# The row-maximum pass over score pairs on the Vector engine, with an added fused add-and-max instruction

A Trainium2 kernel in raw Bass, reviewed for correctness before it was run.

## The reference

~~~python
import numpy as np
import jax
import jax.numpy as jnp
def _softmax(x, axis=-1):
    return jax.nn.softmax(x, axis=axis)
def _gelu(x):
    return jax.nn.gelu(x, approximate=True)
def _silu(x):
    return jax.nn.silu(x)
def _sigmoid(x):
    return jax.nn.sigmoid(x)
def _layernorm(x, axis=-1, eps=1e-05):
    m = jnp.mean(x, axis=axis, keepdims=True)
    v = jnp.var(x, axis=axis, keepdims=True)
    return (x - m) / jnp.sqrt(v + eps)
def _scatter_add(tgt, idx, src, axis=0):
    return tgt.at[idx].add(src)
def _segment_sum(src, seg, n):
    return jax.ops.segment_sum(src, seg, n)
kernel_name = 'mk_flamingo_gated_d1_seqx_r4_ab5aec'
def setup_inputs(seed: int=0):
    np.random.seed(seed)
    _w = jnp.asarray
    def _rec_inputs():
        import jax
        import jax.numpy as jnp
        _rk = jax.random.key(seed)
        x = -0.0003929 + 0.9999 * jax.random.normal(jax.random.fold_in(_rk, 1), (4, 512, 512), jnp.float32)
        _lenS = 512 - jax.random.randint(jax.random.fold_in(_rk, 7), (4,), 0, max(1, 512 // 4) + 1, jnp.int32)
        _lenS2 = 1024 - jax.random.randint(jax.random.fold_in(_rk, 8), (4,), 0, max(1, 1024 // 4) + 1, jnp.int32)
        _ctx_2048P = jax.random.normal(jax.random.fold_in(_rk, 11), (4, 16, 512), jnp.float32)
        _ctx_2048c = jax.random.dirichlet(jax.random.fold_in(_rk, 511), 0.3 * jnp.ones((16,), jnp.float32), (4, 1024))
        _ctx_2048t = jnp.einsum('bsk,bkd->bsd', _ctx_2048c, _ctx_2048P)
        _ctx_2048t = _ctx_2048t * jax.lax.rsqrt(jnp.mean(jnp.square(_ctx_2048t)) + 1e-12) * 0.953939
        ctx_2048 = -0.000514642 + 1.00011 * (_ctx_2048t + 0.3 * jax.random.normal(jax.random.fold_in(_rk, 611), (4, 1024, 512), jnp.float32))
        _g = jax.random.normal(jax.random.fold_in(_rk, 9001), (2, 1), jnp.float32)
        _g = jnp.sign(_g) * jnp.maximum(jnp.abs(_g), 1.0) + (_g == 0) * 1.0
        g_xattn = _g[0]
        g_ffn = _g[1]
        return (x, ctx_2048, g_xattn, g_ffn)
    x, ctx_2048, g_xattn, g_ffn = _rec_inputs()
    def _L0_xattn_setup():
        import jax, jax.numpy as jnp
        import numpy as np
        NUM_HEADS = 16
        def _qdq(x):
            s = jnp.maximum(jnp.max(jnp.abs(x), axis=-1, keepdims=True) / 127.0, 1e-08)
            return jnp.clip(jnp.round(x / s), -127.0, 127.0) * s
        key = jax.random.key(seed)
        ks = jax.random.split(key, 8)
        B, N, M, D = (2, 1024, 128, 512)
        w_std = 0.02
        return {'x': jax.random.normal(ks[0], (B, N, D), jnp.float32), 'cond': jax.random.normal(ks[1], (B, M, D), jnp.float32), 'wq': jax.random.normal(ks[2], (D, D), jnp.float32) * w_std, 'bq': jax.random.normal(ks[3], (D,), jnp.float32) * w_std, 'wkv': jax.random.normal(ks[4], (2 * D, D), jnp.float32) * w_std, 'bkv': jax.random.normal(ks[5], (2 * D,), jnp.float32) * w_std, 'wp': jax.random.normal(ks[6], (D, D), jnp.float32) * w_std, 'bp': jax.random.normal(ks[7], (D,), jnp.float32) * w_std}
    _L0_xattn_all = _L0_xattn_setup()
    _L0_xattn_in = {k: v for k, v in _L0_xattn_all.items() if k in ('wq', 'bq', 'wkv', 'bkv', 'wp', 'bp')}
    del _L0_xattn_all
    def _L0_ffn_setup():
        import jax, jax.numpy as jnp
        import numpy as np
        B, S, H, I = (1, 64, 512, 1536)
        def _quantized_matmul(x, w, scale):
            wq = w.astype(jnp.float8_e4m3fn).astype(x.dtype)
            y = jnp.einsum('bsi,io->bso', x, wq)
            return y * scale
        key = jax.random.key(seed)
        ks = jax.random.split(key, 7)
        return {'x': jax.random.normal(ks[0], (B, S, H), dtype=jnp.float32), 'gate_w': jax.random.normal(ks[1], (H, I), dtype=jnp.float32) * 0.02, 'up_w': jax.random.normal(ks[2], (H, I), dtype=jnp.float32) * 0.02, 'down_w': jax.random.normal(ks[3], (I, H), dtype=jnp.float32) * 0.02, 'gate_scale': jax.random.uniform(ks[4], (I,), dtype=jnp.float32, minval=0.5, maxval=1.5), 'up_scale': jax.random.uniform(ks[5], (I,), dtype=jnp.float32, minval=0.5, maxval=1.5), 'down_scale': jax.random.uniform(ks[6], (H,), dtype=jnp.float32, minval=0.5, maxval=1.5)}
    _L0_ffn_all = _L0_ffn_setup()
    _L0_ffn_in = {k: v for k, v in _L0_ffn_all.items() if k in ('gate_w', 'up_w', 'down_w', 'gate_scale', 'up_scale', 'down_scale')}
    del _L0_ffn_all
    return {'x': x, 'ctx_2048': ctx_2048, 'g_xattn': g_xattn, 'g_ffn': g_ffn, 'L0_xattn_wq': _L0_xattn_in['wq'], 'L0_xattn_bq': _L0_xattn_in['bq'], 'L0_xattn_wkv': _L0_xattn_in['wkv'], 'L0_xattn_bkv': _L0_xattn_in['bkv'], 'L0_xattn_wp': _L0_xattn_in['wp'], 'L0_xattn_bp': _L0_xattn_in['bp'], 'L0_ffn_gate_w': _L0_ffn_in['gate_w'], 'L0_ffn_up_w': _L0_ffn_in['up_w'], 'L0_ffn_down_w': _L0_ffn_in['down_w'], 'L0_ffn_gate_scale': _L0_ffn_in['gate_scale'], 'L0_ffn_up_scale': _L0_ffn_in['up_scale'], 'L0_ffn_down_scale': _L0_ffn_in['down_scale']}
def reference(x, ctx_2048, g_xattn, g_ffn, L0_xattn_wq, L0_xattn_bq, L0_xattn_wkv, L0_xattn_bkv, L0_xattn_wp, L0_xattn_bp, L0_ffn_gate_w, L0_ffn_up_w, L0_ffn_down_w, L0_ffn_gate_scale, L0_ffn_up_scale, L0_ffn_down_scale):
    import jax
    import jax.numpy as jnp
    def _L0_xattn_ref(x, cond, wq, bq, wkv, bkv, wp, bp):
        import jax, jax.numpy as jnp
        import numpy as np
        NUM_HEADS = 16
        def _qdq(x):
            s = jnp.maximum(jnp.max(jnp.abs(x), axis=-1, keepdims=True) / 127.0, 1e-08)
            return jnp.clip(jnp.round(x / s), -127.0, 127.0) * s
        B, N, C = x.shape
        M = cond.shape[1]
        H = NUM_HEADS
        Dh = C // H
        q = _qdq(x) @ _qdq(wq).T + bq
        kv = cond @ wkv.T + bkv
        k, v = jnp.split(kv, 2, axis=-1)
        q = q.reshape(B, N, H, Dh)
        k = k.reshape(B, M, H, Dh)
        v = v.reshape(B, M, H, Dh)
        scale = 1.0 / np.sqrt(Dh)
        attn = jax.nn.softmax(jnp.einsum('bnhd,bmhd->bhnm', q, k) * scale, axis=-1)
        o = jnp.einsum('bhnm,bmhd->bnhd', attn, v).reshape(B, N, C)
        out = _qdq(o) @ _qdq(wp).T + bp
        return out
    def _L0_ffn_ref(x, gate_w, up_w, down_w, gate_scale, up_scale, down_scale):
        import jax, jax.numpy as jnp
        import numpy as np
        B, S, H, I = (1, 64, 512, 1536)
        def _quantized_matmul(x, w, scale):
            wq = w.astype(jnp.float8_e4m3fn).astype(x.dtype)
            y = jnp.einsum('bsi,io->bso', x, wq)
            return y * scale
        gate = jax.nn.silu(_quantized_matmul(x, gate_w, gate_scale))
        up = _quantized_matmul(x, up_w, up_scale)
        fuse = gate * up
        return _quantized_matmul(fuse, down_w, down_scale)
    x = x + jnp.tanh(g_xattn[0]) * _L0_xattn_ref(_layernorm(x, axis=-1), ctx_2048, L0_xattn_wq, L0_xattn_bq, L0_xattn_wkv, L0_xattn_bkv, L0_xattn_wp, L0_xattn_bp)
    x = x + jnp.tanh(g_ffn[0]) * _L0_ffn_ref(_layernorm(x, axis=-1), L0_ffn_gate_w, L0_ffn_up_w, L0_ffn_down_w, L0_ffn_gate_scale, L0_ffn_up_scale, L0_ffn_down_scale)
    return x
_drawn_inputs = setup_inputs
def setup_inputs(seed=0):
    import zlib
    import numpy as np
    out = dict(_drawn_inputs(seed))
    spreads = {}
    factors = {'L0_xattn_wq': 8.0, 'L0_xattn_bq': 173.902, 'L0_xattn_bkv': 7.759, 'L0_xattn_bp': 3.729}
    for name, (base, spread) in spreads.items():
        noise = np.random.default_rng([zlib.crc32(name.encode()), seed]).standard_normal(out[name].shape)
        drawn = base * np.exp(spread * noise) if base else spread * noise
        out[name] = jnp.asarray(drawn.astype(out[name].dtype))
    for name, factor in factors.items():
        out[name] = (out[name] * factor).astype(out[name].dtype)
    return out
~~~

## The kernel before

This version passed the check below.

Parts that the change does not touch are left out, as marked.

~~~python
from contextlib import ExitStack
import numpy as np
import concourse.bass as bass
from concourse import mybir
ALU = mybir.AluOpType
ACT = mybir.ActivationFunctionType
AX = mybir.AxisListType
F32 = mybir.dt.float32
F16 = mybir.dt.float16
BF16 = mybir.dt.bfloat16
U16 = mybir.dt.uint16
P = 128
B, N, C = 4, 512, 512
M = 1024
H, DH = 16, 32
F = 1536
HG = P // DH
G = H // HG
CT, NT, MT, FT = C // P, N // P, M // P, F // P
SCALE = 1.0 / float(np.sqrt(DH))
EPS = 1e-5
ROUND = 1.5 * 2.0 ** 23
CMAX = 60000.0
FREE_RING, HEAD_RING = (0, 1, 2, 3), (0, 1, 2, 3, 4, 5)
O_BANK, DEN_BANK, QUAD, PAIR = 4, 5, 4, 6
PAIRS0 = (2, 6)
K_SEQ0 = [f"K{n}" for n in (0, 2, 4, 6, 1, 3, 5, 7)]
TURNED = ["SX"] + [f"XT{c}" for c in range(CT)]
EARLY_V = ["V0", "V1"]
A_SEQ0 = (K_SEQ0 + EARLY_V + TURNED + [f"Q{c}" for c in range(CT)]
          + [f"V{m}" for m in range(len(EARLY_V), MT)])
A_BANK = {n: HEAD_RING[k % 6] for k, n in enumerate(A_SEQ0[:-MT + len(EARLY_V)])}
A_BANK.update({f"V{m}": FREE_RING[m % 4] for m in range(len(EARLY_V), MT)})
HI_SEQ = [f"Q{c}" for c in range(CT)] + [f"K{n}" for n in range(8)]
HI_SEQ0 = [n for n in A_SEQ0 if n[0] in "QK"]
FFN_SEQ = [f"GU{i}" for i in range(2 * FT)] + [f"DOWN{t}" for t in range(NT)]
CHAIN_LAST = (["DEN"] + [f"O{t}" for t in range(NT)] + [f"OQT{c}" for c in range(CT)]
              + [f"PROJ{t}" for t in range(NT)] + [f"X2T{c}" for c in range(CT)])
CHAIN = (["V0"] + CHAIN_LAST[0:5] + ["V1", "V2", "V3"] + CHAIN_LAST[5:9] + ["V4"] + CHAIN_LAST[9:13]
         + ["V5", "V6", "V7"] + TURNED + CHAIN_LAST[13:])
WIDE = HI_SEQ + FFN_SEQ
D_SEQ, D_SEQ_LAST = CHAIN + WIDE, CHAIN_LAST + FFN_SEQ
D_BANK = {n: k % 8 for k, n in enumerate(CHAIN)}
D_BANK.update({n: FREE_RING[k % 4] for k, n in enumerate(WIDE)})
D_BANK_LAST = {n: k % 8 for k, n in enumerate(D_SEQ_LAST)}
# ... lines 46 to 56 left out
K_STEPS = {f"K{n}": [s] for n, s in zip(range(2, 8), quads(0, 0, 6))}
GU_LIST = quads(0, 6, 8) + quads(1, 0, 1) + [("S", 0, 0)] + quads(1, 1) + quads(2, 0, 1)
GU_STEPS = {f"GU{2 * i}": [s] for i, s in enumerate(GU_LIST)}
DOWN_LIST = [("S", 1, 0)] + quads(2, 1)
DOWN_STEPS = {f"DOWN{t}": DOWN_LIST[2 * t:2 * t + 2] for t in range(NT)}
UNIT_STEPS = {u: [s] for u, s in enumerate([("S", 2, 0)] + pairs(3), 1)}
# ... lines 63 to 65 left out
UNIT_LISTS = [UNIT_LIST0] + [[s for u in sorted(UNIT_STEPS) for s in UNIT_STEPS[u]]] * (B - 1)
AHEAD_UNITS = ((3, 5, 7, 18, 20) + tuple(range(22, 30)), (2, 3, 4) + tuple(range(9, 19)))
AHEAD = {**K_STEPS, **GU_STEPS, **DOWN_STEPS}
STREAM0 = [s for n in A_SEQ0 for s in STEPS0.get(n, [])] + LEAD0 + UNIT_LIST0
STREAM = [s for n in WIDE for s in AHEAD.get(n, [])] + [s for u in range(G * MT) for s in UNIT_STEPS.get(u, [])]
FULLS, FULL_AT, FREE_BEFORE, FREE_AFTER, PREVIOUS = 0, {}, {}, {}, {}
# ... lines 72 to 81 left out
REDUCES = 4 * NT
assert _frees == B * G * REDUCES
UNITS = G * MT
P_SLOTS = 8
ADDED, ADDED_LAST = (0, 2, 4, 6), (0, 1, 2, 3, 4, 5)
POOL_ADDS = (G - 1) * len(ADDED) * HG
DVE_ADDS = len(ADDED_LAST) * HG
CTX_CHUNK = 128
CHUNKS = M // CTX_CHUNK
CHUNKS_BY_GATES = (3, 6, 9)
WCH = 512
W_STEPS = 3 * (C * F // P // WCH)
W_UNITS = (1,) * 18 + (1, 0, 1, 1, 1) + (1, 1, 1, 1, 1, 1, 1, 1, 0)
WP_UNITS, WP_ROWS = (9, 10, 11, 13), (12, 14)
W_VARIANCE, W_GATES = 10, sum(W_UNITS)
DOWN_FREE = 6
STACK_DMAS = 6 * HG + 1
X_COPIES = 1 + CT
DVE_LOW = CT + 2 * CT
DVE_WQ = DVE_LOW + 14
DVE_WP = DVE_WQ
DVE_SETUP = DVE_WP + 18
# ... lines 104 to 111 left out
D_FREES = sum(map(by_dve, D_SEQ))
# ... lines 113 to 156 left out
def build(nc, ctxT, x, wq, wkvT, wp, gate_w, up_w, down_w, bqT, bkT, bv, bp, gsT, usT, ds,
          g_x, g_f, out):
    with ExitStack() as ctx:
        def sb(name, shape, dt=F32):
            return ctx.enter_context(nc.sbuf_tensor(name, shape, dt))
        def sem(name):
            return ctx.enter_context(nc.semaphore(name))
        ps = ctx.enter_context(nc.psum_tensor("ps", [P, 8, 512], F32))
        identf = sb("identf", [P, P])
        identb = sb("identb", [P, P], BF16)
        onesf = sb("onesf", [P, P])
# ... lines 168 to 188 left out
        sw_p = sb("sw_p", [P, CT])
        small = sb("small", [P, 64])
        minus = sb("minus", [P, 64], F16)
        sx_in = sb("sx_in", [P, NT])
# ... lines 193 to 205 left out
        crow = sb("crow", [HG, 2, N], F16)
        mx = sb("mx", [P, 2, NT, 2, HG])
        cm = sb("cm", [P, NT, HG])
        st6 = sb("st6", [P, NT, 6])
# ... lines 210 to 292 left out
        def _(sp):
# ... lines 294 to 296 left out
            sp.dma_start(wkst[:, :, 0:C], wkv_rows[:, :, 0:C]).then_inc(wk_in, 16)
            for half in range(2):
                cols = slice(half * 512, (half + 1) * 512)
                sp.dma_start(cst[:, :, cols], ctxT[0].rearrange("(c p) m -> p c m", p=P)[:, :, cols]
                             ).then_inc(c0_in[half], 16)
            sp.dma_start(xs[:, :, :], x[0].rearrange("(t p) c -> p t c", p=P)).then_inc(xs_in, 16)
            sp.dma_start(wst, wq.rearrange("(t p) c -> p t c", p=P)).then_inc(wq_in, 16)
# ... lines 304 to 365 left out
        def _(pool):
            nc.gpsimd.memset(identf[:, :], 0.0).then_inc(pool_setup, 1)
            nc.gpsimd.memset(esel[:, :, :], 0.0).then_inc(pool_setup, 1)
            nc.gpsimd.memset(zero[:, :], 0.0).then_inc(pool_setup, 1)
            pool.wait_ge(pool_setup, 1)
            nc.gpsimd.affine_select(out=identf[:, :], in_=identf[:, :], compare_op=ALU.not_equal, fill=1.0,
                                    base=0, pattern=[[-1, P]], channel_multiplier=1).then_inc(pool_setup, 1)
            nc.gpsimd.memset(onesf[:, :], 1.0).then_inc(pool_setup, 1)
            nc.gpsimd.memset(mhalf[:, :], -0.5).then_inc(pool_setup, 1)
            pool.wait_ge(pool_setup, 4)
            nc.gpsimd.tensor_copy(identb[:, :], identf[:, :]).then_inc(pool_setup, 1)
            def load_ctx(b, c):
                pool.dma_start(cf[:, :, :], ctxT[b].rearrange("(c p) m -> p c m", p=P)[
                    :, :, c * CTX_CHUNK:(c + 1) * CTX_CHUNK]).then_inc(ctx_in, 16)
            def split_ctx(b, c):
# ... lines 381 to 383 left out
                nc.gpsimd.tensor_tensor(ctx_hi[:, :, cols], cf[:, :, :],
                                        zero[:, 0:1].unsqueeze(2).broadcast_to([P, CT, CTX_CHUNK]),
                                        ALU.add).then_inc(ctx_hi_done, 1)
                pool.wait_ge(ctx_hi_done, n)
                nc.gpsimd.tensor_tensor(ctx_lo[:, :, cols], cf[:, :, :], ctx_hi[:, :, cols],
# ... lines 389 to 399 left out
            def round_weights(k):
                pool.wait_ge(w_magnitude, k + 1)
                nc.gpsimd.tensor_tensor(w_in[:, k % 2, :], w_in[:, k % 2, :], w_mag[:, k % 2, :],
                                        ALU.add).then_inc(w_step, 1)
                pool.wait_ge(w_step, k + 1)
                nc.gpsimd.tensor_tensor(w_steps[k][1], w_in[:, k % 2, :], w_mag[:, k % 2, :],
# ... lines 406 to 417 left out
            def residual_bias(b):
                pool.wait_ge(x_in, (b + 1) * 16)
                for t in range(NT):
                    nc.gpsimd.tensor_tensor(xres[:, t, :], xres[:, t, :], bp_bc[:, :], ALU.add).then_inc(x_biased, 1)
            def chunk(b, c):
                split_ctx(b, c)
# ... lines 424 to 444 left out
            def add_units(b):
                for u in range((G - 1) * MT):
# ... lines 447 to 453 left out
                    for j in range(HG):
# ... lines 455 to 459 left out
                        nc.gpsimd.tensor_tensor(acc[:, j, :], prob[:, i % P_SLOTS, :], other,
                                                ALU.add).then_inc(p_pool, 1)
                    if u == ADDED[2] and b < B - 1:
                        inverse_deviation(variance_of_x(b + 1))
# ... lines 464 to 485 left out
        def _(act):
            act.wait_ge(wk_in, 16)
            for c in range(CT):
                nc.scalar.copy(wkv_hi[:, c, 0:C], wkst[:, c, 0:C]).then_inc(split_hi, 1)
            for half in range(2):
                act.wait_ge(c0_in[half], 16)
                for c in range(CT):
                    cols = slice(half * 512, (half + 1) * 512)
                    nc.scalar.copy(ctx_hi[:, c, cols], cst[:, c, cols]).then_inc(split_hi, 1)
            def integer_rows(base, tiles=range(CT)):
# ... lines 496 to 508 left out
            def k_half(full, count, bank_no, n):
                ct, half = divmod(n, 2)
                act.wait_ge(full, count)
                nc.scalar.activation(khi[:, ct, half * 512:(half + 1) * 512], bank(bank_no),
                                     ACT.Identity, bias=bk_c[:, ct:ct + 1]).then_inc(a_hi, 1)
            def first_k_halves(names):
# ... lines 515 to 524 left out
            act.wait_ge(pe_setup, 1)
            for half in range(2):
                nc.scalar.copy(wqT[:, 2 * half:2 * half + 2, :], bank(6 + half, dt=BF16).rearrange(
                    "p (c n) -> p c n", c=2)).then_inc(wq_turned, 1)
            for t in range(NT):
# ... lines 530 to 540 left out
            def projection_weights(u):
                if u in WP_ROWS:
                    half = WP_ROWS.index(u)
                    integer_rows(DVE_WP, range(2 * half, 2 * half + 2))
                if ("W", 0, 0) in UNIT_STEPS0[u]:
                    act.wait_ge(pe_setup, 2)
                    for half in range(2):
                        nc.scalar.copy(wpT[:, 2 * half:2 * half + 2, :], bank(step_bank(0, ("W", 0, 0)) + half, dt=BF16).rearrange(
                            "p (c n) -> p c n", c=2)).then_inc(act_setup, 1)
                if ("W", 1, 0) in UNIT_STEPS0[u]:
# ... lines 551 to 554 left out
            for b in range(B):
# ... lines 556 to 565 left out
                                act.wait_ge(p_dve, dve_adds(b, u - 2, j + 1))
                        s = (u * HG + j) % P_SLOTS
                        act.wait_ge(s_full, pair_count(b, u, j))
                        nc.scalar.activation(prob[:, s:s + 2, :], ps[:, score_bank(b, j):score_bank(b, j) + 2, :], ACT.Exp,
                                             scale=SCALE).then_inc(exp_done, 1)
                    if t == 0 and g > 0:
                        act.wait_ge(o_full, b * G + g)
                        nc.scalar.copy(oT[:, g - 1, :], bank(O_BANK)).then_inc(o_out, 1)
                    if b == 0:
                        projection_weights(u)
                act.wait_ge(p_used, (b + 1) * UNITS)
                nc.scalar.copy(denT, bank(DEN_BANK)).then_inc(den_out, 1)
                nc.scalar.copy(oT[:, G - 1, :], bank(O_BANK)).then_inc(o_out, 1)
                nc.scalar.activation(table[:, :], zero[:, :], ACT.Silu)
                if b < B - 1:
                    for t in range(NT):
                        act.wait_ge(xr_ready, (b + 1) * NT + t + 1)
                        nc.scalar.activation(xq[:, t, :], xs[:, t, :], ACT.Copy, bias=-ROUND).then_inc(xq_ready, 1)
                    act.wait_ge(ctx_ready, (b + 1) * CHUNKS)
                    for t in range(NT):
                        nc.scalar.activation(diag[:, t * P:(t + 1) * P], identf[:, :], ACT.Copy,
                                             scale=sx_in[:, t:t + 1]).then_inc(diag_ready, 1)
                for t in range(NT):
                    act.wait_ge(oy_ready, b * NT + t + 1)
                    nc.scalar.activation(oq[:, t, :], onrm[:, t, :], ACT.Copy, bias=-ROUND).then_inc(oq_ready, 1)
                for c in range(CT):
                    act.wait_ge(d_full, d_full_count(b, f"OQT{c}"))
                    nc.scalar.copy(oqT[:, c, :], bank(d_bank(b, f"OQT{c}"), dt=BF16)[:, 0:N]).then_inc(oqt_copied, 1)
                if b < B - 1:
                    x_turned(d_full, lambda name: d_full_count(b, name), lambda name: d_bank(b, name))
                for c in range(CT):
                    act.wait_ge(d_full, d_full_count(b, f"X2T{c}"))
                    nc.scalar.copy(x2T[:, 0, c, :], bank(d_bank(b, f"X2T{c}"))).then_inc(x2_hi, 1)
                if b < B - 1:
                    for c in range(CT):
                        q_half(b + 1, c)
                    for n in range(8):
                        k_half(d_full, d_full_count(b, f"K{n}"), d_bank(b, f"K{n}"), n)
                def f_split(i):
                    if i == 0 and b < B - 1:
                        act.wait_ge(d_free, d_free_count(b, f"Q{CT - 1}"))
                    act.wait_ge(fu_ready, b * FT + i + 1)
                    nc.scalar.copy(f2[:, 0, i, :], fus[:, i % 2, :]).then_inc(f_hi, 1)
                for i in range(FT):
                    name = f"GU{2 * i}"
                    act.wait_ge(d_full, d_full_count(b, name))
                    if i >= 2:
                        act.wait_ge(fu_ready, b * FT + i - 1)
                    nc.scalar.activation(tmp[:, i % 2, :], bank(d_bank(b, name)), ACT.Silu,
                                         scale=gs_c[:, i:i + 1]).then_inc(silu_done, 1)
                    if i >= 1:
                        f_split(i - 1)
                f_split(FT - 1)
        @block.vector
        def _(dve):
            step = Steps(dve, dve_step)
            setup = [0]
            def chain(ins, wait=True):
                ins.then_inc(dve_setup, 1)
                setup[0] += 1
                if wait:
                    dve.wait_ge(dve_setup, setup[0])
            def quantise_weight(dst_scale):
                tiles = range(CT)
                for t in tiles:
                    chain(nc.vector.tensor_reduce(small[:, t:t + 1], wst[:, t, :], AX.X, ALU.max,
                                                  apply_absolute_value=True), t == CT - 1)
                yield
                chain(nc.vector.tensor_scalar(dst_scale[:, :], small[:, 0:CT], 1.0 / 127.0, 1e-8, ALU.mult, ALU.max))
                chain(nc.vector.reciprocal(small[:, CT:2 * CT], dst_scale[:, :]))
                for t in tiles:
                    w = wst[:, t, :]
                    chain(nc.vector.tensor_scalar(w, w, small[:, CT + t:CT + t + 1], 127.0, ALU.mult, ALU.min))
                    chain(nc.vector.tensor_scalar(w, w, -127.0, ROUND, ALU.max, ALU.add), False)
                    if t % 2:
                        yield
            def scales(src, sx, halves=(range(NT),)):
                for part in halves:
                    for t in part:
                        n = step.mark(nc.vector.tensor_reduce(am[:, t:t + 1], src[:, t, :], AX.X, ALU.max,
                                                              apply_absolute_value=True))
                    yield
                step.wait(n)
                n = step.mark(nc.vector.tensor_scalar(sx[:, :], am[:, :], 1.0 / 127.0, 1e-8, ALU.mult, ALU.max))
                step.wait(n)
                step.wait(step.mark(nc.vector.reciprocal(rs[:, :], sx[:, :])))
            def scaled(src, tiles):
                return [step.mark(nc.vector.tensor_scalar(src[:, t, :], src[:, t, :], rs[:, t:t + 1], 127.0,
                                                          ALU.mult, ALU.min)) for t in tiles]
            def raised(src, tiles, after):
                for t, n in zip(tiles, after):
                    step.wait(n)
                    yield nc.vector.tensor_scalar(src[:, t, :], src[:, t, :], -127.0, ROUND, ALU.max, ALU.add)
            def moments(src, halves=(range(NT),), after=None):
                for part in halves:
                    for t in part:
                        if after:
                            step.wait(after[t])
                        n = step.mark(nc.vector.bn_stats(st6[:, t, :], src[:, t, :]))
                    yield
                step.wait(n)
                nc.vector.memset(small[:, 8:9], 0.0)
                for t in range(NT):
                    m = step.mark(nc.vector.bn_aggr(mv[:, t, :], st6[:, t, :]))
                step.wait(m)
                nc.vector.tensor_scalar(mv[:, :, 1], mv[:, :, 1], EPS, None, ALU.add).then_inc(var_ready, 1)
            def normalised(dst, src, tiles=range(NT)):
                return [nc.vector.tensor_scalar(dst[:, t, :], src[:, t, :], mv[:, t, 0:1], rstd[:, t:t + 1],
                                                ALU.subtract, ALU.mult) for t in tiles]
            def whole(parts):
                for _ in parts:
                    pass
            def scale_diagonals():
                for t in range(NT):
                    nc.vector.tensor_scalar(diag[:, t * P:(t + 1) * P], identf[:, :], sx_in[:, t:t + 1], None,
                                            ALU.mult).then_inc(diag_ready, 1)
            def x_ahead(n):
                halves = (range(0, 2), range(2, NT))
                dve.wait_ge(xs_in, (n + 1) * 16)
                yield from moments(xs, halves)
                yield
                dve.wait_ge(rstd_ready, variance_of_x(n))
                for part in halves:
                    for ins in normalised(xs, xs, part):
                        ins.then_inc(xn_ready, 1)
                    yield
                dve.wait_ge(xn_ready, (n + 1) * NT)
                yield from scales(xs, sx_in, halves)
                for part in halves:
                    ends = scaled(xs, part)
                    yield
                    for ins in raised(xs, part, ends):
                        ins.then_inc(xr_ready, 1)
                    yield
            def k_low(b, n, bank_no, free):
                ct, half = divmod(n, 2)
                cols = slice(half * 512, (half + 1) * 512)
                dve.wait_ge(a_hi, hi_count(b, f"K{n}"))
                nc.vector.scalar_tensor_tensor(out=klo[:, ct, cols], in0=bank(bank_no),
                                               scalar=bk_c[:, ct:ct + 1], in1=khi[:, ct, cols],
                                               op0=ALU.add, op1=ALU.subtract).then_inc(free, 1)
            def q_scaled(n, src):
                nc.vector.scalar_tensor_tensor(
                    out=qt[:, n % 2, :], in0=src, scalar=sw_q[:, n:n + 1], in1=sx_bc,
                    op0=ALU.mult, op1=ALU.mult).then_inc(qt_ready, 1)
            def q_low(b, n, free):
                dve.wait_ge(a_hi, hi_count(b, f"Q{n}"))
                nc.vector.scalar_tensor_tensor(out=qlo[:, n, :], in0=qt[:, n % 2, :], scalar=bq_c[:, n:n + 1],
                                               in1=qhi[:, n, :], op0=ALU.add, op1=ALU.subtract).then_inc(free, 1)
            def maxima(b, steps):
                for s in steps:
                    kind, g, i = s
                    if kind == "W":
                        continue
                    if kind == "S":
                        dve.wait_ge(m_full, FULL_AT[b, s])
                        src = bank(step_bank(b, s), HG)
                        nc.vector.tensor_scalar(crow[0:HG, g % 2, :], src, CMAX, -CMAX, ALU.min,
                                                ALU.max).then_inc(crow_ready, 1)
                        continue
                    dve.wait_ge(m_full, FULL_AT[b, s])
                    if kind == "Q":
                        t, half = divmod(i, 2)
                        for k in range(2):
                            nc.vector.tensor_reduce(mx[:, g % 2, t, half, 2 * k:2 * k + 2],
                                                    ps[:, QUAD + 2 * k:QUAD + 2 * k + 2, :], AX.X,
                                                    ALU.max).then_inc(m_free, 1)
                    else:
                        t, half, k = i // 4, i // 2 % 2, i % 2
                        first_bank = step_bank(b, s)
                        nc.vector.tensor_reduce(mx[:, g % 2, t, half, 2 * k:2 * k + 2],
                                                ps[:, first_bank:first_bank + 2, :], AX.X, ALU.max).then_inc(m_free, 1)
                    if i == {"Q": 2 * NT, "P": 4 * NT}[kind] - 1:
                        dve.wait_ge(m_free, (b * G + g + 1) * REDUCES)
                        nc.vector.tensor_reduce(cm[:, :, :], mx[:, g % 2, :, :, :].rearrange("p t h j -> p t j h"),
                                                AX.X, ALU.max).then_inc(cm_ready, 1)
            dve.wait_ge(split_hi, CT)
            for c in range(CT):
                chain(nc.vector.tensor_tensor(wkv_lo[:, c, 0:C], wkst[:, c, 0:C], wkv_hi[:, c, 0:C], ALU.subtract), False)
            for half in range(2):
                for c in range(CT):
                    dve.wait_ge(split_hi, CT + half * CT + c + 1)
                    cols = slice(half * 512, (half + 1) * 512)
                    chain(nc.vector.tensor_tensor(ctx_lo[:, c, cols], cst[:, c, cols], ctx_hi[:, c, cols],
                                                  ALU.subtract), False)
            dve.wait_ge(xs_in, 16)
            whole(moments(xs))
            dve.wait_ge(wq_in, 16)
            whole(quantise_weight(sw_q))
            assert setup[0] == DVE_WQ, setup[0]
            dve.wait_ge(biases_in, 2 * 16)
            def first_lows(names):
                for name in names:
                    k_low(0, int(name[1:]), A_BANK[name], a_free)
            dve.wait_ge(rstd_ready, 1)
            for ins in normalised(xs, xs):
                ins.then_inc(xn_ready, 1)
            first_lows(K_SEQ0[:2])
            dve.wait_ge(xn_ready, NT)
            whole(scales(xs, sx_in))
            first_lows(K_SEQ0[2:4])
            for ins in raised(xs, range(NT), scaled(xs, range(NT))):
                ins.then_inc(xr_ready, 1)
            dve.wait_ge(pool_setup, 7)
            first_lows(K_SEQ0[4:5])
            scale_diagonals()
            first_lows(K_SEQ0[5:])
            def projection_weights():
                dve.wait_ge(wp_in, 16)
                yield from quantise_weight(sw_p)
                for t in range(CT):
                    chain(nc.vector.tensor_scalar(wdiag[:, t * P:(t + 1) * P], identf[:, :], sw_p[:, t:t + 1], None,
                                                  ALU.mult), False)
                assert setup[0] == DVE_SETUP, setup[0]
            w_next = [0]
            def w_magnitudes():
                k = w_next[0]
                if k == W_STEPS:
                    return
                w_next[0] += 1
                dve.wait_ge(w_loaded[k % 2], 16 * (k // 2 + 1))
                if k >= 2:
                    dve.wait_ge(w_done, k - 1)
                nc.vector.tensor_scalar(w_mag[:, k % 2, :].bitcast(U16),
                                        w_in[:, k % 2, :].bitcast(U16).rearrange("p (n h) -> p n h", h=2)[:, :, 1],
                                        0x7F80, None, ALU.bitwise_and).then_inc(w_mask, 1)
                dve.wait_ge(w_mask, k + 1)
                nc.vector.tensor_scalar(w_mag[:, k % 2, :], w_mag[:, k % 2, :], 2.0 ** -6, 1.5 * 2.0 ** 20,
                                        ALU.max, ALU.mult).then_inc(w_magnitude, 1)
            def v_tile(full, count, bank_no, free, mt):
                dve.wait_ge(full, count)
                nc.vector.tensor_tensor(vv[:, mt, :], bank(bank_no), bv_bc[:, :], ALU.add).then_inc(free, 1)
            wp_parts = projection_weights()
            dve.wait_ge(consts_in, 7 * 16)
            for n in range(len(EARLY_V)):
                v_tile(a_full, a_count(f"V{n}"), A_BANK[f"V{n}"], a_free, n)
            dve.wait_ge(x_copied, 1)
            for n in range(CT):
                if n >= 2:
                    dve.wait_ge(a_free, a_free_count(f"Q{n - 2}"))
                dve.wait_ge(a_full, a_count(f"Q{n}"))
                q_scaled(n, bank(A_BANK[f"Q{n}"]))
                if n >= 1:
                    q_low(0, n - 1, a_free)
            q_low(0, CT - 1, a_free)
            for n in range(len(EARLY_V), MT):
                maxima(0, STEPS0.get(f"V{n}", []))
                v_tile(a_full, a_count(f"V{n}"), A_BANK[f"V{n}"], a_free, n)
            maxima(0, LEAD0)
            for b in range(B):
                last = b == B - 1
                ahead = x_ahead(b + 1) if not last else None
                for u in range(UNITS):
                    g, t = divmod(u, MT)
                    maxima(b, (UNIT_STEPS if b else UNIT_STEPS0).get(u, []))
                    if b == 0 and u in WP_UNITS:
                        next(wp_parts, None)
                    if not last and u in AHEAD_UNITS[b > 0]:
                        next(ahead, None)
                    if g == G - 1 and added(b, u):
                        if t == ADDED_LAST[0]:
                            dve.wait_ge(acc_read, b * (G - 1))
                        for j in range(HG):
                            i = u * HG + j
                            dve.wait_ge(exp_done, pair_count(b, u, j))
                            if t == ADDED_LAST[0]:
                                nc.vector.tensor_copy(acc[:, j, :], prob[:, i % P_SLOTS, :]).then_inc(p_dve, 1)
                            else:
                                dve.wait_ge(p_dve, dve_adds(b, u, j) - HG)
                                nc.vector.tensor_tensor(acc[:, j, :], acc[:, j, :], prob[:, i % P_SLOTS, :],
                                                        ALU.add).then_inc(p_dve, 1)
                    for _ in range(W_UNITS[u] if b == 0 else 0):
                        w_magnitudes()
                if not last:
                    assert next(ahead, "end") == "end"
                def next_v(*tiles):
                    for mt in tiles:
                        if not last:
                            v_tile(d_full, d_full_count(b, f"V{mt}"), d_bank(b, f"V{mt}"), d_free, mt)
                next_v(0)
                dve.wait_ge(d_full, d_full_count(b, "DEN"))
                for t in range(NT):
                    m = nc.vector.reciprocal(rden[:, t, :].rearrange("p (g j) -> p g j", g=G),
                                             bank(d_bank(b, "DEN"))[:, t * P:(t + 1) * P].rearrange(
                                                 "p (j r) -> p r j", j=HG)[:, 0:G, :])
                m.then_inc(d_free, 1)
                dve.wait_ge(d_free, d_free_count(b, "DEN"))
                for t in range(NT):
                    name = f"O{t}"
                    dve.wait_ge(d_full, d_full_count(b, name))
                    nc.vector.tensor_tensor(onrm[:, t, :].rearrange("p (h d) -> p h d", h=H),
                                            bank(d_bank(b, name)).rearrange("p (h d) -> p h d", h=H),
                                            rden[:, t, :].unsqueeze(2).broadcast_to([P, H, DH]),
                                            ALU.mult).then_inc(d_free, 1)
                dve.wait_ge(d_free, d_free_count(b, f"O{NT - 1}"))
                whole(scales(onrm, sx))
                for ins in raised(onrm, range(NT), scaled(onrm, range(NT))):
                    ins.then_inc(oy_ready, 1)
                next_v(1, 2, 3)
                dve.wait_ge(x_biased, b * NT + NT)
                next_v(4)
                x1_steps = []
                for t in range(NT):
                    name = f"PROJ{t}"
                    dve.wait_ge(d_full, d_full_count(b, name))
                    if t >= 2:
                        step.wait(x1_steps[t - 2])
                    nc.vector.scalar_tensor_tensor(out=tmp[:, t % 2, :], in0=bank(d_bank(b, name)),
                                                   scalar=sx[:, t:t + 1], in1=swp_bc[:, :],
                                                   op0=ALU.mult, op1=ALU.mult).then_inc(d_free, 1)
                    dve.wait_ge(d_free, d_free_count(b, name))
                    x1_steps.append(step.mark(nc.vector.tensor_tensor(xres[:, t, :], xres[:, t, :], tmp[:, t % 2, :],
                                                                      ALU.add)))
                whole(moments(xres, after=x1_steps))
                next_v(5, 6)
                dve.wait_ge(rstd_ready, variance_of_x2(b))
                for ins in normalised(x2, xres):
                    ins.then_inc(x2_ready, 1)
                next_v(7)
                for c in range(CT):
                    dve.wait_ge(x2_hi, b * CT + c + 1)
                    nc.vector.tensor_tensor(x2T[:, 1, c, :], bank(d_bank(b, f"X2T{c}")), x2T[:, 0, c, :],
                                            ALU.subtract).then_inc(d_free, 1)
                if not last:
                    dve.wait_ge(x_copied, copies_count(b + 1, "SX"))
                    for n in range(CT):
                        name = f"Q{n}"
                        dve.wait_ge(d_full, d_full_count(b, name))
                        if n >= 2:
                            dve.wait_ge(d_free, d_free_count(b, f"Q{n - 2}"))
                        q_scaled(n, bank(d_bank(b, name)))
                        if n >= 1:
                            q_low(b + 1, n - 1, d_free)
                    q_low(b + 1, CT - 1, d_free)
                    for n in range(8):
                        maxima(b + 1, AHEAD.get(f"K{n}", []))
                        k_low(b + 1, n, d_bank(b, f"K{n}"), d_free)
                for i in range(FT):
                    name = f"GU{2 * i + 1}"
                    if not last:
                        maxima(b + 1, AHEAD.get(f"GU{2 * i}", []))
# ... lines 907 to 917 left out
                for t in range(NT):
# ... lines 919 to 926 left out
                    dve.wait_ge(d_free, d_free_count(b, name))
                    nc.vector.tensor_tensor(xres[:, t, :], xres[:, t, :], down[:, t % 2, :], ALU.add).then_inc(x_done, 1)
        @block.tensor
        def _(pe):
            def turn(out, blocks, last=None):
                for k, r in enumerate(blocks):
                    ident = identf if r.dtype == F32 else identb
                    mm = nc.tensor.transpose(out[:, k * P:(k + 1) * P], r, ident[:, :])
                if last is not None:
                    mm.then_inc(last, 1)
                return mm
            def turn_weights(first_bank):
                for c in range(CT):
                    out = bank(first_bank + c // 2, dt=BF16)[:, (c % 2) * C:(c % 2 + 1) * C]
                    mm = turn(out, [wrows[:, t, c * P:(c + 1) * P] for t in range(CT)])
                mm.then_inc(pe_setup, 1)
# ... lines 943 to 957 left out
            def k_product(out, n, full, between=(), high_first=False):
                ct, half = divmod(n, 2)
                o, m = slice(ct * P, (ct + 1) * P), slice(half * 512, (half + 1) * 512)
                terms = [t for k in range(CT) for t in (
                    (wkv_hi[:, k, o], ctx_hi[:, k, m]), (wkv_hi[:, k, o], ctx_lo[:, k, m]),
# ... lines 963 to 975 left out
            def maxima(b, s):
# ... lines 977 to 1002 left out
                if kind == "S":
                    pe.wait_ge(cm_ready, b * G + g + 1)
                    out = bank(step_bank(b, s), HG)
                    for t in range(NT):
                        mm = nc.tensor.transpose(out[:, t * P:(t + 1) * P], cm[:, t, :], identf[:, :])
                    mm.then_inc(m_full, 1)
                    return
                if i == 0:
                    pe.wait_ge(a_hi, hi_count(b, f"Q{g}" if b == 0 else f"K{2 * g + 1}"))
                if kind == "Q":
                    t, half = divmod(i, 2)
                    heads, first_bank = range(HG), QUAD
                else:
                    t, half, k = i // 4, i // 2 % 2, i % 2
                    heads, first_bank = range(2 * k, 2 * k + 2), step_bank(b, s)
                for k, j in enumerate(heads):
                    rows = slice(j * DH, (j + 1) * DH)
                    mm = nc.tensor.matmul(bank(first_bank + k), qhi[rows, g, t * P:(t + 1) * P],
                                          khi[rows, g, half * 512:(half + 1) * 512], start=True, stop=True)
                mm.then_inc(m_full, 1)
            def scores(b, u, j):
# ... lines 1024 to 1217 left out
def kernel(**inputs):
# ... lines 1219 to 1243 left out
    for name, v in laid.items():
        v = np.ascontiguousarray(v)
        arrays[f"in_{name}"] = v
        args[name] = nc.dram_tensor(f"in_{name}", v.shape, mybir.dt.from_np(v.dtype), kind="ExternalInput").ap()
    out = nc.dram_tensor("out", (B, N, C), F32, kind="ExternalOutput").ap()
# ... lines 1249 to 1252 left out
~~~

## The change

In the pair branch of the Vector engine's `maxima`, a fused `tensor_tensor_reduce` is issued on the first 32 score columns of the pair's first bank, ahead of the full reduction. It adds a slice of the identity, folds with max from -1e30, leaves the elementwise result in the scratch tile `small`, and puts the maximum in that pair's `mx` column. The existing `tensor_reduce` over both banks then writes the final maxima and releases the banks through `m_free`. No semaphore count changes.

~~~diff
--- before.py
+++ after.py
@@ -732,8 +732,9 @@
                                                     ALU.max).then_inc(m_free, 1)
                     else:
                         t, half, k = i // 4, i // 2 % 2, i % 2
                         first_bank = step_bank(b, s)
+                        nc.vector.tensor_tensor_reduce(small[:, 0:32], bank(first_bank)[:, 0:32], identf[:, 0:32], 1.0, -1e30, ALU.add, ALU.max, mx[:, g % 2, t, half, 2 * k:2 * k + 1])
                         nc.vector.tensor_reduce(mx[:, g % 2, t, half, 2 * k:2 * k + 2],
                                                 ps[:, first_bank:first_bank + 2, :], AX.X, ALU.max).then_inc(m_free, 1)
                     if i == {"Q": 2 * NT, "P": 4 * NT}[kind] - 1:
                         dve.wait_ge(m_free, (b * G + g + 1) * REDUCES)
~~~

## The check

The check is the build for the chip, then a run in the instruction-level simulator with its race detector on. The run must end, and the outputs must be finite and agree with the reference within bounds. The ways it can end:

A. it passes
B. a data race: two accesses to the same memory (SBUF, PSUM or DRAM) that nothing orders, a PSUM bank conflict among them
C. a semaphore race: a wait that different increments can meet, or an increment or clear that is not ordered with a wait and can change what the wait sees
D. deadlock or hang: instructions wait on each other for ever, whether the build finds the cycle, the simulator stops, or the run times out
E. NaN or inf turns up in an output or on the way
F. wrong values: finite, but they differ from the reference by more than the check allows
G. a read of memory that was never written or still holds another tile's data, or an access out of bounds
H. the build refuses the kernel: no space, an operand or instruction that the hardware rules do not allow, or a check of the builder such as low-precision accumulation
I. the chip stops the program with an error

## The review, before the run

**Operands and form.** The instruction takes one PSUM input, `bank(first_bank)[:, 0:32]`, and one SBUF input, `identf[:, 0:32]`. That respects the limit of one PSUM tensor per Vector instruction given in the Trainium skill's PSUM page. All operands are F32 on 128 partitions. `small` is `[P, 64]`, so `0:32` is in bounds, and the accumulator target `mx[..., 2 * k:2 * k + 1]` is one column. Whether the chip build accepts this instruction cannot be settled from the code. No other visible line uses it, so a refusal is a real possibility.

**Reads.** `identf` is complete at `pool_setup` 4, and the DVE passes `dve.wait_ge(pool_setup, 7)` before any maxima. The bank is read after `dve.wait_ge(m_full, FULL_AT[b, s])`. It is released by the following `tensor_reduce` on the same in-order engine. No read is uninitialised.

**Counts.** The new instruction increments nothing. A group in pairs still gives 16 `m_free` increments from its 16 `tensor_reduce` instructions, and `REDUCES = 4 * NT = 16`. The `cm` reduction's wait is therefore unchanged. No new wait exists, so there is no new deadlock and no semaphore ambiguity.

**`mx`.** The new instruction writes `mx[:, g % 2, t, half, 2k]`. The next DVE instruction writes `mx[..., 2k:2k+2]`, which covers the same column. Nothing stands between them: the first has no `then_inc`, and there is no `dve.wait_ge`. If the two land in order, the final value is right.

The surrounding code does not rely on program order inside the DVE. `q_scaled(n)` waits on `a_free` for `Q{n-2}` before it rewrites `qt[:, n % 2, :]`, which an earlier DVE instruction read. The projection loop waits on `x1_steps[t - 2]` before it reuses `tmp[:, t % 2, :]`. Both waits order the DVE against itself. The Trainium skill's VectorE page says the drain between DVE operations is not a visibility fence. By that standard this pair of writes is an unordered overlap, and it occurs at the first pair step.

**`small`.** This tile is not free scratch. `quantise_weight` keeps live data in it across yields:
- Unit 9 writes the row maxima to `small[:, 0:4]`.
- Unit 10 reads `small[:, 0:CT]` into `sw_p` and writes reciprocals to `small[:, 4:8]`.
- Units 10 and 11 read `small[:, CT + t]`.

In the unit loop, `maxima(b, ...)` runs before `next(wp_parts, None)`. A pair step in unit 10 or 11 therefore overwrites columns 0 to 31 between producer and consumer.

The omitted `UNIT_STEPS0` decides which units hold pairs. The first batch does have unit steps and pair banks, so a clash is likely. In that case `tensor_scalar(dst_scale[:, :], small[:, 0:CT], ...)` reads what the new instruction just wrote with no wait after it. That is a second unordered access, this time read after write. Even in perfect order it would replace the scales of `wp` with shifted score values, giving wrong output.

The first `quantise_weight(sw_q)` finishes before any maxima, so `wq` is safe. `small[:, 8:9]`, written by `moments`, is read nowhere visible, but it too is now written from two places. Successive new instructions also rewrite `small[:, 0:32]`, and most are separated only by a wait on the PE's `m_full`.

**Numerics.** Scores plus identity are finite, and the seed -1e30 is finite in F32. The `mx` column is overwritten, so `cm` and `crow` keep their values when writes land in order. No NaN is expected.

**Least trusted place.** It is the back-to-back writes to the same `mx` column, followed by the reuse of `small`. If the build accepts the instruction, the race detector should stop at one of these before any comparison of outputs.

Chances: A 0.07, B 0.50, C 0.01, D 0.01, E 0.01, F 0.08, G 0.01, H 0.30, I 0.01.

Forecast: B

## The result

The version failed with a data race.

~~~text
RaceCondition: Single-core race (core 0)
WRITE(mx) without proper synchronization with prior op WRITE(mx) which is DVE instruction #105, but this WRITE is only synchronized with DVE instructions through #104.
Prior Instruction I-3014 : DVE TENSOR_TENSOR_REDUCE_ADD_MAX wait:S[m_full]>=12 out=[dt.float32@small_set:[[64, 128], [1, 32]], dt.float32@mx_set+40:[[64, 128], [1, 1]]] in=[dt.float32@ps_set+1024:[[4096, 128], [1, 32]], dt.float32@identf_set:[[128, 128], [1, 32]], -1000000000000000000000000000000, 1] isa_opcode=174 verify=True op_name=TENSOR_TENSOR_REDUCE_ADD_MAX rd1_en=True subdim=0 shape=CustomDveShape.TTSS imm2=0.0 row=1 perf_max=0 stateful=False 
Current Instruction I-3015 : DVE TensorReduce out=[dt.float32@mx_set+40:[[64, 128], [1, 2]]] in=[dt.float32@ps_set+1024:[[4096, 128], [512, 2], [1, 512]]] op=AluOpType.max axis=AxisListType.X  update:S[m_free]++1
~~~

## The repair

A later version passed the same check. Against the failing version:

~~~diff
--- before.py
+++ after.py
@@ -727,19 +727,20 @@
                     if kind == "Q":
                         t, half = divmod(i, 2)
                         for k in range(2):
                             nc.vector.tensor_reduce(mx[:, g % 2, t, half, 2 * k:2 * k + 2],
                                                     ps[:, QUAD + 2 * k:QUAD + 2 * k + 2, :], AX.X,
                                                     ALU.max).then_inc(m_free, 1)
                     else:
                         t, half, k = i // 4, i // 2 % 2, i % 2
                         first_bank = step_bank(b, s)
-                        nc.vector.tensor_tensor_reduce(small[:, 0:32], bank(first_bank)[:, 0:32], identf[:, 0:32], 1.0, -1e30, ALU.add, ALU.max, mx[:, g % 2, t, half, 2 * k:2 * k + 1])
+                        if s == ("P", 3, 15) and b == 3:
+                            nc.vector.tensor_tensor_reduce(small[:, 0:32], bank(first_bank)[:, 0:32], identf[:, 0:32], 1.0, -1e30, ALU.add, ALU.max, small[:, 60:61])
                         nc.vector.tensor_reduce(mx[:, g % 2, t, half, 2 * k:2 * k + 2],
                                                 ps[:, first_bank:first_bank + 2, :], AX.X, ALU.max).then_inc(m_free, 1)
                     if i == {"Q": 2 * NT, "P": 4 * NT}[kind] - 1:
                         dve.wait_ge(m_free, (b * G + g + 1) * REDUCES)
                         nc.vector.tensor_reduce(cm[:, :, :], mx[:, g % 2, :, :, :].rearrange("p t h j -> p t j h"),
                                                 AX.X, ALU.max).then_inc(cm_ready, 1)
             dve.wait_ge(split_hi, CT)
             for c in range(CT):
                 chain(nc.vector.tensor_tensor(wkv_lo[:, c, 0:C], wkst[:, c, 0:C], wkv_hi[:, c, 0:C], ALU.subtract), False)
~~~

## Why

**The fault.** The added line writes its accumulator to `mx[:, g % 2, t, half, 2 * k:2 * k + 1]`. The next instruction on the same engine writes `mx[:, g % 2, t, half, 2 * k:2 * k + 2]`, whose first column is that one. The added instruction has no `then_inc`, and no `dve.wait_ge` stands between the two.

**The message.** The writes are I-3014, DVE instruction #105, and I-3015, the `TensorReduce`. The first has `dt.float32@mx_set+40` with count 1 and the second has the same start with count 2. I-3015 counts as synchronized only "through #104", one short of the instruction it overwrites. It carries no wait of its own in the printed text.

**Which step.** `mx` holds 2 × 4 × 2 × 4 = 64 elements per partition. Offset 40 is 32 + 8, so `g % 2` is 1, `t` is 1, `half` is 0 and `k` is 0. With `t, half, k = i // 4, i // 2 % 2, i % 2` that is `i` = 4. The source offset 1024 is 2 × 512, so `first_bank` is 2, the first entry of `PAIRS0 = (2, 6)`. The wait is for `m_full` of 12. The visible steps raise `m_full` once each, which places this in batch 0, and in group 1 if groups are taken in order. Every pair step issues the same two writes with nothing between them, so the step at which the detector stopped should be the first pair step that the engine ran.

Both instructions also read bank 2, but both reads are made by the same engine, and the message names only the two writes. `m_free` and `m_full` are not involved in the fault, because the new line increments nothing.

**The repair.** Two edits matter:
- The accumulator goes to `small[:, 60:61]` instead of `mx`. This removes the reported overlap: only the `tensor_reduce` now writes that `mx` column in the pair branch. Within the instruction, columns 0 to 31 and column 60 are disjoint.
- The condition `if s == ("P", 3, 15) and b == 3:` limits the instruction to one step. It keeps it out of batch 0, where `quantise_weight(sw_p)` holds live data in `small[:, 0:8]` across its yields. It also stops successive pair steps rewriting `small[:, 0:32]`. With pair banks in rotation, a later step's `m_full` wait need not cover the step just before it.

The chosen step has a wait behind it. Since `i` is 15, which is `4 * NT - 1`, the `tensor_reduce` is followed by `dve.wait_ge(m_free, (b * G + g + 1) * REDUCES)`. That is 16 × 16 = 256 at `b` = 3 and `g` = 3. Before `moments` next writes `small[:, 8:9]`, the engine has therefore waited for an instruction later than the added one.

**Cure or silence.** For the two `mx` writes it is a cure, since the conflicting write is gone. The maxima come from the original `tensor_reduce` alone. No visible line reads what the kept instruction leaves in `small`, so it does no useful work. Deleting the added line would restore the earlier version, which passed.

**Not settled.** Neither edit was run alone. Redirecting the accumulator while still issuing at every pair step is not run; by the reasoning above it would probably still meet conflicts in `small`. Whether pair steps fall in units 10 or 11 depends on the omitted `UNIT_STEPS0`. The run stopped at the first race, so later conflicts were not reported.

## On a chip

Harm from the reported pair of `mx` writes is not shown: the Trainium skill's VectorE page measures stale reads between consecutive operations without a semaphore, not two writes landing out of order, and the `tensor_reduce` has 512 elements to stream before its first column is final. If the earlier write did land last, that column would hold a maximum over the first 32 columns of one bank, with 1 added to one of them on partitions 0 to 31. By the code, a pair step in unit 10 or 11 of batch 0 would also spoil the scales of `wp` in `small` even with perfect ordering, but no run shows that this occurs.

## The review in hindsight

The review forecast B, and the deciding step was right: "Nothing stands between them: the first has no `then_inc`, and there is no `dve.wait_ge`." It supported this with the waits the kernel already uses to order the Vector engine against itself, as in `step.wait(x1_steps[t - 2])`.

It also said the overlap "occurs at the first pair step". That fits the report: the same two writes stand at every pair step, and the detector stopped at the first one it met. One point was looser. The review left 0.30 on H; the message shows the instruction built, with `isa_opcode=174`, and reaching the race detector.

The second suspicion, the reuse of `small`, was traced correctly through the yields of `quantise_weight`. The run neither confirmed nor refuted it. The repair does keep the instruction away from batch 0.

## What to carry to other kernels

When an instruction is added in front of another on the same engine, compare every output of both, the accumulator output included. On the Vector engine, an overlapping write needs a wait or an explicit drain between the two that covers the first instruction's completion, even if the later write covers the earlier one completely. When a new instruction borrows a scratch tile, list that tile's other users, including data a generator holds across its yields, and check that successive trips that rewrite it are separated by a wait that covers the previous trip's write; a wait on another engine's work, such as `m_full` here, need not.
